# A change to a kernel

A Trainium2 kernel in raw Bass. Each change is traced through the code before it is run; then its result is given, and at the end why.

## The inputs

From the reference program:

~~~python
kernel_name = 'mk_adaln_ffn_d1_seqx_r4_936328'
_drawn_inputs = setup_inputs
def setup_inputs(seed: int=0):
    np.random.seed(seed)
    _w = jnp.asarray
    def _rec_inputs():
        import jax
        import jax.numpy as jnp
        _rk = jax.random.key(seed)
        x = -1.394e-06 + 0.9999 * jax.random.normal(jax.random.fold_in(_rk, 1), (16, 256, 512), jnp.float32)
        _lenS = 256 - jax.random.randint(jax.random.fold_in(_rk, 7), (16,), 0, max(1, 256 // 4) + 1, jnp.int32)
        _lenS2 = 256 - jax.random.randint(jax.random.fold_in(_rk, 8), (16,), 0, max(1, 256 // 4) + 1, jnp.int32)
        cond_2048 = -0.00499425 + 1.0058 * jax.random.normal(jax.random.fold_in(_rk, 11), (16, 512), jnp.float32)
        return (x, cond_2048)
    x, cond_2048 = _rec_inputs()
    def _L0_cond_setup():
        import jax, jax.numpy as jnp
        import numpy as np
        B, T, D = (16, 128, 512)
        key = jax.random.key(seed)
        k0, k1, k2, k3 = jax.random.split(key, 4)
        scale = 1.0 / np.sqrt(D)
        return {'initial_state': jax.random.normal(k0, (B, D), jnp.float32), 'inputs': jax.random.normal(k1, (B, T, D), jnp.float32), 'W_ih': jax.random.normal(k2, (D, 3 * D), jnp.float32) * scale, 'W_hh': jax.random.normal(k3, (D, 3 * D), jnp.float32) * scale, 'b_ih': jnp.zeros((3 * D,), jnp.float32), 'b_hh': jnp.zeros((3 * D,), jnp.float32)}
    _L0_cond_all = _L0_cond_setup()
    _L0_cond_in = {k: v for k, v in _L0_cond_all.items() if k in ('W_ih', 'W_hh', 'b_ih', 'b_hh')}
    del _L0_cond_all
    def _L0_ffn_setup():
        import jax, jax.numpy as jnp
        import numpy as np
        TOP_K = 2
        key = jax.random.key(seed)
        ks = jax.random.split(key, 5)
        B, T, D, E, H = (4, 512, 512, 8, 352)
        s = 1.0 / np.sqrt(D)
        sh = 1.0 / np.sqrt(H)
        return {'x': jax.random.normal(ks[0], (B, T, D), dtype=jnp.float32), 'Wg': jax.random.normal(ks[1], (E, D), dtype=jnp.float32) * s, 'W1': jax.random.normal(ks[2], (E, H, D), dtype=jnp.float32) * s, 'W2': jax.random.normal(ks[3], (E, H, D), dtype=jnp.float32) * s, 'W3': jax.random.normal(ks[4], (E, D, H), dtype=jnp.float32) * sh}
    _L0_ffn_all = _L0_ffn_setup()
    _L0_ffn_in = {k: v for k, v in _L0_ffn_all.items() if k in ('Wg', 'W1', 'W2', 'W3')}
    del _L0_ffn_all
    return {'x': x, 'cond_2048': cond_2048, 'L0_cond_W_ih': _L0_cond_in['W_ih'], 'L0_cond_W_hh': _L0_cond_in['W_hh'], 'L0_cond_b_ih': _L0_cond_in['b_ih'], 'L0_cond_b_hh': _L0_cond_in['b_hh'], 'L0_ffn_Wg': _L0_ffn_in['Wg'], 'L0_ffn_W1': _L0_ffn_in['W1'], 'L0_ffn_W2': _L0_ffn_in['W2'], 'L0_ffn_W3': _L0_ffn_in['W3']}
def setup_inputs(seed=0):
    import zlib
    import numpy as np
    out = dict(_drawn_inputs(seed))
    spreads = {'L0_cond_b_ih': (0.0, 0.1), 'L0_cond_b_hh': (0.0, 0.323)}
    factors = {'cond_2048': 3.616}
    for name, (base, spread) in spreads.items():
        noise = np.random.default_rng([zlib.crc32(name.encode()), seed]).standard_normal(out[name].shape)
        drawn = base * np.exp(spread * noise) if base else spread * noise
        out[name] = jnp.asarray(drawn.astype(out[name].dtype))
    for name, factor in factors.items():
        out[name] = (out[name] * factor).astype(out[name].dtype)
    return out
~~~

## The kernel

This version passes the check below. Parts that the changes do not touch are left out, as marked.

~~~python
from contextlib import ExitStack
import concourse.bass as bass
from concourse import mybir
F32 = mybir.dt.float32
F32R = mybir.dt.float32r
F16 = mybir.dt.float16
I32 = mybir.dt.int32
U32 = mybir.dt.uint32
ALU = mybir.AluOpType
ACT = mybir.ActivationFunctionType
AX_X = mybir.AxisListType.X
RMAX = bass.bass_isa.ReduceOp.max
P = 128
def gru_moe_kernel(nc, x_feat, x_tok, h0_feat, w_hh, b_feat, w_gate, w_units, w_inproj, out):
    CHUNKS, _, K, CHUNK_TOK = x_feat.shape
    B = h0_feat.shape[2]
    D = K * P
    M = 3 * K
    E = w_gate.shape[2]
    UNITS = w_units.shape[0]
    HE = UNITS * P // E
    WI = w_inproj.shape[0]
    MW = M // WI
    NTOK = CHUNKS * CHUNK_TOK
    T = NTOK // B
    BS = 4
    BTOK = BS * B
    UNITS_X = NTOK // P
    GS = P // B
    GROUPS = NTOK // P
    CAP = NTOK
    SLOTS = CAP // P
    DUMMY = E * SLOTS
    TILES = (2 * NTOK + E * (P - 1)) // P
    FULL = -((E * (P - 1) - 2 * NTOK) // P)
    NOBODY = 1 << 20
    HB = 3
    PARTS = ((0, 0), (0, 1), (1, 0))
    assert GS == 8 and E == 8 and HE == 352 and TILES == 71 and FULL == 57
    FIRST = 52
    CYCLE = 4
    MAIN_TILES = (T - FIRST) // CYCLE
    MAG_AT = tuple((5 * e, 5 * e + 1, 5 * e + 2) for e in range(7)) + ((41, 42, 38),)
    HIGH_AT = tuple((5 * e + 5, 5 * e + 6, 5 * e + 7) for e in range(7)) + ((45, 47, 49),)
    ORDER = ((0, 1, 2),) * 7 + ((1, 0, 2),)
    RAW_SLOT = (7, 6, 5, 6, 7, 6, 7, 7)
    RAW_AFTER = {3: 1, 4: 0, 5: 3, 6: 4, 7: 6}
    OUT_AT = (12, 22, 32, 42)
    def base(j):
        return FIRST + CYCLE * j
    def stage(j):
        return (j + 7) // 2 if j < FULL else GROUPS
    BLOCKS = T // BS
    BATCH = M // 2
    def batch_at(t):
        i, s = divmod(t, BS)
        return [("G", 2 * (i + 1) + s - 2)] if s >= 2 and i + 1 < BLOCKS else []
    def blocks(t):
        work = [("P1", e) for e in range(E) if t == max(MAG_AT[e]) + 1]
        work += [("P2", e) for e in range(E) if t == max(MAG_AT[e]) + 2]
        if t // GS + 1 < UNITS_X and t % GS < 2:
            work += [("X1" if t % GS == 0 else "X2", t // GS + 1)]
        work += batch_at(t)
        j, s = divmod(t - FIRST, CYCLE)
        if j >= 0:
            before = [("T", j - 1)], [("D0", j - 1)], [("D1", j - 1)], []
            work += ([("A", j)], [("B", j)], [], [])[s] + (before[s] if j else [])
        if t >= FIRST - 3 and s == 1:
            work += [("E", j + 1)]
        g, s = divmod(t - GS, GS)
        if g >= 0 and s in (2, 3):
            work += [("R1" if s == 2 else "R2", g)]
        if (t + 1 - FIRST) % CYCLE == 0 and t + 1 >= FIRST:
            work += [("X", (t + 1 - FIRST) // CYCLE)]
        return work
    main = [b for t in range(T) for b in blocks(t)]
    LAST = GROUPS - 1
    tail = [("R1", LAST)]
    for j in range(MAIN_TILES, TILES + 2):
        if j < TILES:
            tail += [("A", j)]
        if j + 1 < TILES:
            tail += [("E", j + 1), ("X", j + 1)]
        if j == MAIN_TILES:
            tail += [("R2", LAST)]
        if j - 2 >= MAIN_TILES - 1:
            tail += [("D0", j - 2), ("D1", j - 2)]
        if j < TILES:
            tail += [("B", j)]
        if j - 1 < TILES:
            tail += [("T", j - 1)]
    TR_NO = {b: n for n, b in enumerate([b for b in main + tail if b[0] in ("T", "R1")
                                              or b[0] == "X" and b[1] <= MAIN_TILES])}
    ROUTED_BEFORE_A, BATCH_BEFORE_B, B_BEFORE_BATCH = {}, {}, {}
    routed, odd_batch, tile_b, tile_a = 0, 1, 0, 0
    A_BEFORE_R = {}
    for b in main + tail:
        if b[0] == "R1":
            A_BEFORE_R[b[1]] = tile_a
        elif b[0] == "R2" and b[1] < LAST:
            routed = b[1] + 1
        elif b[0] == "A":
            ROUTED_BEFORE_A[b[1]] = routed
            tile_a = b[1] + 1
        elif b[0] == "B":
            BATCH_BEFORE_B[b[1]] = odd_batch
            tile_b = b[1] + 1
        elif b[0] == "G" and b[1] % 2:
            B_BEFORE_BATCH[b[1]] = tile_b
            odd_batch = b[1]
    GRU = "R HN R_HN N_PRE Z N_H Z_NH H_HI H_NEW H_LO".split()
    FFN = "GATE HID MAG EXP UP_SCALE DOWN_SCALE HID_LO".split()
    ROUTE = "SCORE TOP INDEX INDEX_F HOT_0 HOT_1 PAIRS GAP RANK COUNT PICK POS POS_I BASE".split()
    def gru(t, name):
        return len(GRU) * t + GRU.index(name) + 1
    def ffn(j, name):
        return len(FFN) * j + FFN.index(name) + 1
    def route(g, name):
        return len(ROUTE) * g + ROUTE.index(name) + 1
    UP1, UP2, UP3 = 0, 2 * K * HE, 4 * K * HE
    WCOLS = UP3 + 2 * HB * D
    SLOT = WCOLS // 2
    RAW2, RAW3 = K * HE, 2 * K * HE
    with ExitStack() as ctx:
        def sb(name, shape, dt=F32):
            return ctx.enter_context(nc.sbuf_tensor(name, shape, dt))
        def ps(name, shape, dt=F32):
            return ctx.enter_context(nc.psum_tensor(name, shape, dt))
        def sem(name):
            return ctx.enter_context(nc.semaphore(name))
        ident = sb("ident", [P, P], F16)
        earlier = sb("earlier", [P, P], F16)
        ones = sb("ones", [P, P], F16)
        iota_e = sb("iota_e", [P, E])
        row_i = sb("row_i", [P, 1], I32)
        row_no = sb("row_no", [P, 1])
        whh = sb("whh", [P, 2, K, M * P], F16)
        bias = sb("bias", [P, 2, M])
        gi_bias = sb("gi_bias", [P, M])
        bhn = sb("bhn", [P, K, B])
        wg_raw = sb("wg_raw", [P, K, E])
        wg_scaled = sb("wg_scaled", [P, K, E])
        wg = sb("wg", [P, K, E, 2], F16)
        mags = sb("mags", [P, 12])
        sc = sb("sc", [P, 12])
        h_now = sb("h_now", [P, 2, K, B])
        hlog = sb("hlog", [P, 2, K, 2, P], F16)
        rpre = sb("rpre", [P, K, B])
        zpre = sb("zpre", [P, K, B])
# ... lines 150 to 164 left out
        def place(slot, lo, hi):
            return spare[:, slot * SLOT + lo:slot * SLOT + hi]
# ... lines 167 to 169 left out
        WORK = 4 * D
        work = sb("work", [P, WORK // 4 + 2 * HE + HB * P])
        cols = [0]
        def part(n):
            cols[0] += n
            return work[:, cols[0] - n:cols[0]]
        ysc_0 = part(D)
        sig = part(HE)
# ... lines 178 to 186 left out
        def x_slot(j):
            return 0 if j <= MAIN_TILES else (j - MAIN_TILES) % 2
        def y_slot(j):
            return 0 if j < MAIN_TILES else (j + 1 - MAIN_TILES) % 2
        asum = sb("asum", [P, 2])
        hexp = sb("hexp", [P, 1])
# ... lines 193 to 209 left out
        RING = 8
# ... lines 211 to 243 left out
        h_tok = nc.dram_tensor("h_tok", [NTOK, 2 * D], F16, kind="Internal").ap()
        meta = nc.dram_tensor("meta", [(DUMMY + 1) * P, 2], F32, kind="Internal").ap()
# ... lines 246 to 248 left out
        gz_ps = ps("gz_ps", [P, K, 2, B])
        a_ps = ps("a_ps", [P, 512])
        b_ps = ps("b_ps", [P, 512])
        gi_ps = ps("gi_ps", [P, 512])
        y_ps = ps("y_ps", [P, 512])
        tr_ps = ps("tr_ps", [P, 1024], F16)
        BATCH_BANKS = (gi_ps, b_ps)
        def route_ps(g):
            return a_ps if g < LAST else gi_ps
        small_loaded = sem("small_loaded")
        whh_loaded = [sem(f"whh_loaded_{k}") for k in range(K)]
# ... lines 260 to 265 left out
        consts = sem("consts")
        setup = sem("setup")
        whh_mag = sem("whh_mag")
        mags_summed = sem("mags_summed")
# ... lines 270 to 303 left out
        tr_mm = sem("tr_mm")
        tr_taken = sem("tr_taken")
        score_mm = sem("score_mm")
        rank_mm = sem("rank_mm")
        route_ops = sem("route_ops")
# ... lines 309 to 327 left out
        SC_W, SC_H, SC_G, SC_PW, SC_PH, SC_PG, SC_IH, SC_INV, SC_GAP = range(9)
        SC_SEED, SC_MINUS = 10, 11
        def scale(i):
            return sc[:, i:i + 1]
        def inverse(j, i):
            return tsc[:, j % 4, i:i + 1]
        def h_parts(t):
            g, s = divmod(t, GS)
            return hlog[:, g % 2, :, :, s * B:(s + 1) * B]
        def raw_in(e, w):
            if e == E - 1:
                return (place(7, RAW3, RAW3 + RAW2), place(7, 0, RAW2), work[:, 0:HB * D])[w]
            return place(RAW_SLOT[e], *((0, RAW2), (RAW2, RAW3), (RAW3, SLOT))[w])
        def split_out(e, w, i):
            at, size = ((UP1, UP2 // 2), (UP2, UP2 // 2), (UP3, HB * D))[w]
            return wexp[:, e, at + i * size:at + (i + 1) * size]
        def weights(e, w, i):
            at, size = ((UP1, UP2 // 2), (UP2, UP2 // 2), (UP3, HB * D))[w]
            return wexp[:, bass.ds(e, 1), at + i * size:at + (i + 1) * size]
        def wi_raw(p):
            n = MW * K * P
            return spare[:, 2 * SLOT + p * n:2 * SLOT + (p + 1) * n]
        RAW_DMAS = [[16 * n for n in (u, u, HB)] for u in
                    (((e + 1) * HE - 1) // P - e * HE // P + 1 for e in range(E))]
        TURNED = y_ps[0:3, 0:P]
        SPREAD = y_ps[:, P:P + 3]
        X_TURNED = gi_ps[0:1, BATCH * BTOK:BATCH * BTOK + P]
        X_SPREAD = gi_ps[:, 0:1]
        N_BIAS, N_CONSTS, N_SETUP = 2, 21, 64
        block = ctx.enter_context(nc.Block())
        @block.sync
        def _(sp):
            def load_x(u):
                if u:
                    sp.wait_ge(x_lo, u)
                c, at = divmod(u * P, CHUNK_TOK)
                sp.dma_start(x_raw[:], x_feat[c][:, :, at:at + P]).then_inc(x_loaded, 16)
# ... lines 365 to 382 left out
            def load_raw(t):
                for e, before in RAW_AFTER.items():
                    for w in range(3):
                        if e < E - 1 and t == HIGH_AT[before][w] + 2:
                            sp.wait_ge(prep_lo, 3 * before + w + 1)
                            load_units(e, w)
                        elif e == E - 1 and w < 2 and t == HIGH_AT[before][2] + 2:
                            sp.wait_ge(prep_lo, 3 * (before + 1))
                            load_units(e, w)
                        elif e == E - 1 and w == 2 and t == MAG_AT[before][2] + 1:
                            sp.wait_ge(prep_mag, 3 * (before + 1))
                            load_units(e, w)
            def tile_of(j):
                g = stage(j)
                sp.wait_ge(list_ready, g + 1)
                return sp.value_load(tile_list[j:j + 1, g:g + 1], min_val=0, max_val=DUMMY)
            def load_meta(j, v):
                sp.wait_ge(meta_stored, 32 * (min(stage(j), LAST) + 1))
                if j >= RING:
                    sp.wait_ge(y_added, 16 * (j - RING + 1))
                sp.dma_start(mt[:, j % RING], meta[bass.ds(v * P, P), :]).then_inc(mt_loaded[j % RING], 16)
            def load_scales(j, v):
                if j >= 4:
                    sp.wait_ge(ffn_ops, ffn(j - 4, "DOWN_SCALE"))
                elif j == 0:
                    sp.wait_ge(prep_scale, E)
                sp.dma_start(tsc[:, j % 4], etab[:, bass.ds((v >> 5) & 7, 1), :].rearrange("p o n -> p (o n)")
                             ).then_inc(tsc_loaded[j % 4], 16)
            def take_up(j):
                v = tile_of(j)
                load_meta(j, v)
                load_scales(j, v)
            def store_rows(g):
                sp.wait_ge(tr_taken, TR_NO["R1", g] + 1)
                sp.dma_start(h_tok[g * P:(g + 1) * P], xrow[:]).then_inc(h_stored, 16)
            load_x(0)
# ... lines 419 to 451 left out
        def _(pool):
            G = nc.gpsimd
            n_list = [0]
            def chain(ins):
                n_list[0] += 1
                ins.then_inc(list_ops, 1)
                pool.wait_ge(list_ops, n_list[0])
            def gather(j):
# ... lines 460 to 466 left out
                elif j:
                    last = j - 1 if j <= MAIN_TILES else j - 2
                    pool.wait_ge(tr_mm, TR_NO["X", last] + 1)
                else:
                    pool.wait_ge(prep_mag, 3 * E)
                pool.indirect_dma_start(
# ... lines 473 to 475 left out
            def add_rows(j):
                pool.wait_ge(y_taken, j + 1)
                if j:
                    pool.wait_ge(y_added, 16 * j)
                else:
                    pool.wait_ge(out_ready, 16 * len(OUT_AT))
                pool.indirect_dma_start(
                    out=out, out_offset=bass.IndirectOffsetOnAxis(ap=mt[:, j % RING, 0:1].bitcast(I32), axis=0),
                    in_=ysc[y_slot(j)], in_offset=None, compute_op=ALU.add,
                    bounds_check=NTOK - 1, oob_is_err=False).then_inc(y_added, 16)
            def append(g):
                pool.wait_ge(route_ops, route(g, "POS_I"))
                pool.wait_ge(probs, 2 * (g + 1))
                if g == 0:
                    pool.wait_ge(meta_filled, 16)
                for i in range(2):
                    pool.indirect_dma_start(
                        out=meta, out_offset=bass.IndirectOffsetOnAxis(ap=pos_i[:, i:i + 1], axis=0),
                        in_=meta_sb[:, g, i], in_offset=None,
                        bounds_check=DUMMY * P - 1, oob_is_err=False).then_inc(meta_stored, 16)
            def grow(g):
                grown = scan[:, 0, E + 1:2 * E + 1]
                if g < GROUPS:
# ... lines 499 to 502 left out
                    chain(G.tensor_tensor(fill[:], fill[:], done[:], ALU.add))
                else:
                    chain(G.tensor_scalar(grown, fill[:], 0.0, None, ALU.is_gt))
                for i in range(3):
# ... lines 507 to 573 left out
        def _(act):
            S = nc.scalar
            def x_magnitude(u):
                act.wait_ge(x_loaded, 16 * (u + 1))
                if u > 1:
                    act.wait_ge(x_measured, u - 1)
                elif u:
                    act.wait_ge(x_max, 1)
                if u >= 3:
                    act.wait_ge(h_stored, 16 * (u - 2))
                S.activation(xrow[:, 0:K * P], x_raw[:].rearrange("p k t -> p (k t)"), ACT.Abs,
                             accum_out=x_sum[:]).then_inc(x_mag, 1)
            def x_high(u):
                act.wait_ge(x_scaled, u + 1)
                if u:
                    act.wait_ge(gi_mm, 4 * u)
                S.activation(xs[:, 0], x_raw[:], ACT.Copy, scale=x_sc[:]).then_inc(x_hi, 1)
            def wi_magnitude(p):
                act.wait_ge(wi_loaded[p], 16)
                if p:
                    act.wait_ge(wi_mag, p)
                else:
                    act.wait_ge(whh_mag, K)
                S.activation(prep_junk, wi_raw(p), ACT.Abs, accum_out=wi_sum[:, p:p + 1]).then_inc(wi_mag, 1)
            def wi_high(p):
                act.wait_ge(wi_scaled, p + 1)
                S.activation(wih[:, p, 0], wi_raw(p), ACT.Copy, scale=wi_sc[:, p:p + 1]).then_inc(wi_hi, 1)
            def prep(t):
                for e in range(E):
                    if t in MAG_AT[e]:
                        w = MAG_AT[e].index(t)
                        act.wait_ge(raw_loaded[e][w], RAW_DMAS[e][w])
                        if e:
                            act.wait_ge(prep_measured, e)
                        if t:
                            act.wait_ge(prep_mag, sum(a < t for at in MAG_AT for a in at))
                        else:
                            act.wait_ge(wi_mag, WI)
                        raw = raw_in(e, w)
                        S.activation(xgt[:, 0:raw.shape[1]], raw, ACT.Abs, accum_out=prep_sum[:, w:w + 1]
                                     ).then_inc(prep_mag, 1)
                    if t in HIGH_AT[e]:
# ... lines 616 to 618 left out
                        if i == 0:
                            if e == 0:
                                act.wait_ge(setup, N_SETUP)
                            if e == 2:
                                act.wait_ge(wi_lo, WI)
# ... lines 624 to 630 left out
            def seed(gh, values, seeded):
                S.activation(gh[:], values.unsqueeze(2).to_broadcast([P, K, 2, B]), ACT.Copy,
                             scale=scale(SC_SEED)).then_inc(seeded, 1)
            def gi_of(t, gate):
                i, at = t // BS, t % BS * B
                if t % BS == 0:
                    act.wait_ge(gi_taken, WI * i + 2 + gate)
                return gi[:, i % 2, gate * K:(gate + 1) * K, at:at + B]
            def gru_acts(t):
# ... lines 640 to 649 left out
                S.activation(zs[:], zpre[:], ACT.Sigmoid, scale=scale(SC_MINUS)).then_inc(sig_z, 1)
                if t + 1 < T and (t + 1) % BS:
                    seed(gz_ps, gi_of(t + 1, 1), z_seeded)
            def gate_sigmoid(j):
                act.wait_ge(a_mm, j + 1)
                act.wait_ge(tsc_loaded[j % 4], 16 * (j // 4 + 1))
                if j:
                    act.wait_ge(hid_mag, j)
                S.activation(sig[:], a_ps[:, 0:HE], ACT.Sigmoid, scale=inverse(j, 0)).then_inc(sig_a, 1)
            def magnitude(j):
                act.wait_ge(ffn_ops, ffn(j, "HID"))
                S.activation(mag_junk, hid[:], ACT.Abs, accum_out=asum[:, j % 2:j % 2 + 1]
                             ).then_inc(hid_mag, 1)
            def hidden_hi(j):
                act.wait_ge(ffn_ops, ffn(j, "UP_SCALE"))
                if j:
                    act.wait_ge(tr_mm, TR_NO["T", j - 1] + 1)
                S.activation(hid16[:, 0, 0:HE], hid[:], ACT.Copy, scale=hscale[:, 0:1]).then_inc(hid_hi, 1)
            def take_turned(j):
                act.wait_ge(tr_mm, TR_NO["T", j] + 1)
                if j:
                    act.wait_ge(d_mm, j)
                S.copy(hidT[:].rearrange("p c t -> p (c t)"), tr_ps[:, 0:2 * HB * P]).then_inc(tr_taken, 1)
            def take_x(j):
                if j:
                    act.wait_ge(b_mm, j if j <= MAIN_TILES else j - 1)
                dst = xT[x_slot(j)].rearrange("p c t -> p (c t)")
                if j <= MAIN_TILES:
                    act.wait_ge(tr_mm, TR_NO["X", j] + 1)
                    S.copy(dst, tr_ps[:]).then_inc(tr_taken, 1)
                else:
                    act.wait_ge(x_mm, j - MAIN_TILES)
                    S.copy(dst, gn_bank[:].bitcast(F16)).then_inc(x_taken, 1)
            def take_rows(g):
                act.wait_ge(tr_mm, TR_NO["R1", g] + 1)
                if g:
                    act.wait_ge(h_stored, 16 * g)
                act.wait_ge(x_mag, min(g + 3, UNITS_X))
                S.copy(xrow[:], tr_ps[:]).then_inc(tr_taken, 1)
            def take_y(j):
                act.wait_ge(d_mm, j + 1)
                if j:
                    act.wait_ge(y_added, 16 * (j if j < MAIN_TILES else j - 1))
                S.activation(ysc[y_slot(j)], y_ps[:], ACT.Copy, scale=yscale[:, j % 2:j % 2 + 1]
                             ).then_inc(y_taken, 1)
            def probabilities(g):
                act.wait_ge(route_ops, route(g, "GAP"))
                for i in range(2):
                    S.activation(meta_sb[:, g, i, 1:2], gap[:], ACT.Sigmoid,
                                 scale=sc[:, SC_GAP + i:SC_GAP + i + 1]).then_inc(probs, 1)
# ... lines 700 to 711 left out
            x_magnitude(1)
            act.wait_ge(setup, N_SETUP)
            act.wait_ge(gates_open, 1)
            seed(gr_ps, gi_of(0, 0), r_seeded)
            seed(gn_ps, bhn[:], n_seeded)
            seed(gz_ps, gi_of(0, 1), z_seeded)
            for t in range(T):
# ... lines 719 to 741 left out
                prep(t)
                if t + 1 < T and (t + 1) % BS == 0:
                    seed(gz_ps, gi_of(t + 1, 1), z_seeded)
            take_rows(LAST)
            for j in range(MAIN_TILES, TILES):
# ... lines 747 to 749 left out
                if j > MAIN_TILES:
                    take_y(j - 2)
                else:
                    probabilities(LAST)
                take_turned(j - 1)
# ... lines 755 to 760 left out
        def _(dve):
            V = nc.vector
            n_setup = [0]
            def chain(ins):
                n_setup[0] += 1
                ins.then_inc(setup, 1)
                dve.wait_ge(setup, n_setup[0])
            def exponents(bits, exp, sums):
                chain(V.tensor_scalar(bits, sums.bitcast(I32), 0x7F800000, None, ALU.bitwise_and))
                return V.tensor_scalar(exp, bits, 2.0 ** -23, 87.0, ALU.mult, ALU.max)
            def largest(top, diag, turned, n):
                chain(V.tensor_reduce(top[0:n], turned, AX_X, ALU.max))
                return V.tensor_scalar(diag[0:n, 0:n], ident[0:n, 0:n], top[0:n, 0:1], None, ALU.mult)
            def scales(pw, s, spread):
                chain(V.tensor_scalar(pw.bitcast(I32), spread, 2.0 ** 23, None, ALU.mult))
                chain(V.tensor_scalar(s.bitcast(I32), spread, -(2.0 ** 23), float((127 + 14 + 127) << 23),
                                      ALU.mult, ALU.add))
            def x_measure(u):
                dve.wait_ge(x_mag, u + 1)
                if u > 1:
                    dve.wait_ge(x_turned, u - 1)
                exponents(x_bits[:], x_exp[:], x_sum[:]).then_inc(x_measured, 1)
            def x_largest(u):
                dve.wait_ge(x_turned, u)
                if u > 1:
                    dve.wait_ge(x_spread, u - 1)
                largest(x_top, x_diag, X_TURNED, 1).then_inc(x_topped, 1)
            def x_scale(u):
                if u:
                    dve.wait_ge(x_spread, u)
                    scales(x_pw[:], x_sc[:], X_SPREAD)
                    chain(V.tensor_scalar(gi_inv[:, u % 2], wi_pw[:], 2.0 ** -28, x_pw[:], ALU.mult, ALU.mult))
                else:
                    dve.wait_ge(x_max, 1)
                    powers(x_pw[:], x_sc[:], x_max_sb[:])
                dve.sem_inc(x_scaled, 1)
            def x_low(u):
                dve.wait_ge(x_hi, u + 1)
                V.scalar_tensor_tensor(out=xs[:, 1], in0=x_raw[:], scalar=x_sc[:], in1=xs[:, 0],
                                       op0=ALU.mult, op1=ALU.subtract).then_inc(x_lo, 1)
            def wi_scale(p):
                dve.wait_ge(wi_max, p + 1)
                powers(wi_pw[:, p:p + 1], wi_sc[:, p:p + 1], wi_max_sb[:, p:p + 1])
                chain(V.tensor_scalar(gi_inv[:, 0, p:p + 1], wi_pw[:, p:p + 1], 2.0 ** -28, x_pw[:],
                                      ALU.mult, ALU.mult))
                dve.sem_inc(wi_scaled, 1)
            def wi_low(p):
                dve.wait_ge(wi_hi, p + 1)
                V.scalar_tensor_tensor(out=wih[:, p, 1], in0=wi_raw(p), scalar=wi_sc[:, p:p + 1], in1=wih[:, p, 0],
                                       op0=ALU.mult, op1=ALU.subtract).then_inc(wi_lo, 1)
            def take_batch(n):
                i, q = divmod(n, 2)
                dve.wait_ge(gi_mm, n + 1)
                for a in range(2):
                    p = 2 * q + a
                    m = MW * p
                    V.scalar_tensor_tensor(
                        out=gi[:, i % 2, m:m + MW],
                        in0=BATCH_BANKS[q][:, a * MW * BTOK:(a + 1) * MW * BTOK].rearrange("p (m t) -> p m t", t=BTOK),
                        scalar=gi_inv[:, i // 2 % 2, p:p + 1],
                        in1=gi_bias[:, m:m + MW].unsqueeze(2).to_broadcast([P, MW, BTOK]),
                        op0=ALU.mult, op1=ALU.add).then_inc(gi_taken, 1)
            def powers(pw, s, mag):
                chain(V.tensor_scalar(mag, mag, 2.0 ** -40, None, ALU.max))
                chain(V.tensor_scalar(pw.bitcast(I32), mag.bitcast(I32), 0x7F800000, None, ALU.bitwise_and))
                chain(V.tensor_scalar(s.bitcast(I32), pw.bitcast(I32), -1.0, float((127 + 14 + 127) << 23),
                                      ALU.mult, ALU.add))
            def prep(t):
                for e in range(E):
                    s = t - max(MAG_AT[e])
                    if s == 0:
                        dve.wait_ge(prep_mag, 3 * (e + 1))
# ... lines 833 to 836 left out
                    elif s == 2:
# ... lines 838 to 842 left out
                        chain(V.tensor_scalar(etab[:, e, 0:2], prep_pw[:, 0:2], 2.0 ** -14, scale(SC_IH),
                                              ALU.mult, ALU.mult))
                        V.tensor_scalar(etab[:, e, 2:4], prep_pw[:, 2:3].to_broadcast([P, 2]), 2.0 ** -28, None,
                                        ALU.mult).then_inc(prep_scale, 1)
                    if t - 1 in HIGH_AT[e]:
# ... lines 848 to 853 left out
            def gru_step(t):
                now, new = t % 2, (t + 1) % 2
                i, at = t // BS, t % BS * B
                gi_n = gi[:, i % 2, 2 * K:M, at:at + B]
                parts = h_parts(t)
                def after(name):
                    dve.wait_ge(gru_ops, gru(t, name))
                def op(ins):
                    ins.then_inc(gru_ops, 1)
                def halves(dst, gh):
                    op(V.tensor_reduce(dst, gh[:].rearrange("p k a b -> p k b a"), AX_X, ALU.add))
                if t % BS == 0:
                    dve.wait_ge(gi_taken, WI * (i + 1))
                dve.wait_ge(gh_ready, 3 * t + 1)
# ... lines 868 to 888 left out
                op(V.tensor_tensor(parts[:, :, 1], h_now[:, new], parts[:, :, 0], ALU.subtract))
            def route_op(g, name, ins, wait=True):
                ins.then_inc(route_ops, 1)
                if wait:
                    dve.wait_ge(route_ops, route(g, name))
            def choose(g):
                dve.wait_ge(score_mm, g + 1)
                route_op(g, "SCORE", V.tensor_reduce(
                    score[:], route_ps(g)[:, 0:2 * E].rearrange("p (e h) -> p e h", h=2), AX_X, ALU.add))
                route_op(g, "TOP", V.max(top[:], score[:]))
                route_op(g, "INDEX", V.max_index(top_i[:], top[:], score[:]))
                route_op(g, "INDEX_F", V.tensor_copy(top_f[:], top_i[:, 0:2]))
# ... lines 901 to 907 left out
            def take_ranks(g):
                dve.wait_ge(rank_mm, g + 1)
                route_op(g, "RANK", V.tensor_tensor(rank[:], route_ps(g)[:, 0:E], base_e[:], ALU.add), False)
                if g:
                    dve.wait_ge(list_ready, g)
                route_op(g, "COUNT", V.tensor_copy(count[:], route_ps(g)[:, E:2 * E]), False)
            def positions(g):
                dve.wait_ge(route_ops, route(g, "COUNT"))
                route_op(g, "PICK", V.tensor_tensor(pick[:], hot[:], rank[:].unsqueeze(1).to_broadcast([P, 2, E]),
                                                    ALU.mult))
                route_op(g, "POS", V.tensor_reduce(pos[:], pick[:], AX_X, ALU.add))
                if g:
                    dve.wait_ge(meta_stored, 32 * g)
                route_op(g, "POS_I", V.tensor_copy(pos_i[:], pos[:]), False)
                route_op(g, "BASE", V.tensor_tensor(base_e[:], base_e[:], count[:], ALU.add))
            def ffn_op(j, name, ins):
                ins.then_inc(ffn_ops, 1)
                dve.wait_ge(ffn_ops, ffn(j, name))
            def gate(j):
                dve.wait_ge(sig_a, j + 1)
                ffn_op(j, "GATE", V.scalar_tensor_tensor(out=hid[:], in0=a_ps[:, 0:HE], scalar=inverse(j, 0),
                                                         in1=sig[:], op0=ALU.mult, op1=ALU.mult))
            def hidden(j):
                dve.wait_ge(b_mm, j + 1)
                ffn_op(j, "HID", V.scalar_tensor_tensor(out=hid[:], in0=b_ps[:, 0:HE], scalar=inverse(j, 1),
                                                        in1=hid[:], op0=ALU.mult, op1=ALU.mult))
            def hidden_scale(j):
                mag = asum[:, j % 2:j % 2 + 1]
                dve.wait_ge(hid_mag, j + 1)
                ffn_op(j, "MAG", V.tensor_scalar(mag, mag, 2.0 ** -40, None, ALU.max))
                ffn_op(j, "EXP", V.tensor_scalar(hexp[:].bitcast(I32), mag.bitcast(I32), 0x7F800000, None,
                                                 ALU.bitwise_and))
                ffn_op(j, "UP_SCALE", V.tensor_scalar(hscale[:].bitcast(I32), hexp[:].bitcast(I32), -1.0,
                                                      float((127 + 14 + 127) << 23), ALU.mult, ALU.add))
                if j >= 2:
                    dve.wait_ge(y_taken, j - 1)
                ffn_op(j, "DOWN_SCALE", V.tensor_scalar(yscale[:, j % 2:j % 2 + 1], hexp[:],
                                                        mt[:, j % RING, 1:2], inverse(j, 2), ALU.mult, ALU.mult))
            def hidden_lo(j):
                dve.wait_ge(hid_hi, j + 1)
                ffn_op(j, "HID_LO", V.scalar_tensor_tensor(out=hid16[:, 1, 0:HE], in0=hid[:], scalar=hscale[:, 0:1],
                                                           in1=hid16[:, 0, 0:HE], op0=ALU.mult, op1=ALU.subtract))
# ... lines 950 to 952 left out
            assert n_setup[0] == N_BIAS
            chain(V.tensor_copy(bhn[:], bias[:, 1, 2 * K:M].unsqueeze(2).to_broadcast([P, K, B])))
            for e in range(E):
                chain(V.memset(iota_e[:, e:e + 1], float(e)))
# ... lines 957 to 960 left out
            dve.wait_ge(consts, 1)
            chain(V.tensor_copy(ident[:], square[:, 0]))
            chain(V.tensor_copy(earlier[:], square[:, 1]))
            chain(V.tensor_copy(row_no[:], row_i[:]))
            chain(V.tensor_reduce(mags[:, 5:6], h_now[:, 1].rearrange("p k b -> p (k b)"), AX_X, ALU.max,
                                  apply_absolute_value=True))
            chain(V.tensor_reduce(mags[:, 6:7], wg_raw[:].rearrange("p k e -> p (k e)"), AX_X, ALU.max,
                                  apply_absolute_value=True))
            chain(V.tensor_scalar(mags[:, 5:6], mags[:, 5:6], 1.0, None, ALU.max))
            assert n_setup[0] == N_CONSTS, n_setup
            x_scale(0)
            dve.wait_ge(whh_mag, K)
# ... lines 973 to 981 left out
            chain(V.tensor_scalar(scale(SC_MINUS), scale(SC_INV), -1.0, None, ALU.mult))
            first = h_parts(2 * GS - 1)
            chain(V.tensor_scalar(h_now[:, 0], h_now[:, 1], scale(SC_H), None, ALU.mult))
            chain(V.tensor_copy(first[:, :, 0], h_now[:, 0]))
            chain(V.tensor_tensor(first[:, :, 1], h_now[:, 0], first[:, :, 0], ALU.subtract))
            chain(V.tensor_scalar(wg_scaled[:], wg_raw[:], scale(SC_G), None, ALU.mult))
            chain(V.tensor_copy(wg[:, :, :, 0], wg_scaled[:]))
            chain(V.tensor_tensor(wg[:, :, :, 1], wg_scaled[:], wg[:, :, :, 0], ALU.subtract))
            x_low(0)
            for k in range(K):
                chain(V.tensor_scalar(whh[:, 0, k], whh_raw[:, k], scale(SC_W), None, ALU.mult))
            for k in range(K):
                chain(V.scalar_tensor_tensor(out=whh[:, 1, k], in0=whh_raw[:, k], scalar=scale(SC_W),
                                             in1=whh[:, 0, k], op0=ALU.mult, op1=ALU.subtract))
                wi_scale(k)
                if k:
                    wi_low(k - 1)
            assert n_setup[0] == N_SETUP, n_setup
            wi_low(WI - 1)
            take_batch(0)
            take_batch(1)
            x_measure(1)
            for t in range(T):
                gru_step(t)
                for work in batch_at(t):
                    take_batch(work[1])
                j, s = divmod(t - FIRST, CYCLE)
                if j >= 0:
                    if s == 0:
                        gate(j)
                    elif s == 1:
                        hidden(j)
                    elif s == 2:
                        hidden_scale(j)
                    else:
                        hidden_lo(j)
                if t >= GS:
                    g, s = divmod(t - GS, GS)
                    if s == 2:
                        choose(g)
                    elif s == 3:
                        take_ranks(g)
                    elif s == 4:
                        positions(g)
                prep(t)
                if t // GS + 1 < UNITS_X:
                    if t % GS == 0:
                        x_largest(t // GS + 1)
                    elif t % GS == 1:
                        x_scale(t // GS + 1)
                    elif t % GS == 5:
                        x_low(t // GS + 1)
                    elif t % GS == 7 and t // GS + 2 < UNITS_X:
                        x_measure(t // GS + 2)
            choose(LAST)
            for j in range(MAIN_TILES, TILES):
                gate(j)
                if j == MAIN_TILES:
                    take_ranks(LAST)
                    positions(LAST)
                hidden(j)
                hidden_scale(j)
                hidden_lo(j)
        @block.tensor
        def _(pe):
            def recur(t):
                h = h_parts(t - 1 if t else 2 * GS - 1)
                if t:
                    pe.wait_ge(gru_ops, gru(t - 1, "H_HI"))
                pe.wait_ge(r_seeded, t + 1)
                for j in range(K):
                    for k in range(K):
                        pe.matmul(gr_ps[:, j, 0], whh[:, 1, k, j * P:(j + 1) * P], h[:, k, 0],
                                  start=False, stop=False, skip_group_check=True)
                if t:
                    pe.wait_ge(gru_ops, gru(t - 1, "H_LO"))
                for j in range(K):
                    for k in range(K):
                        mm = pe.matmul(gr_ps[:, j], whh[:, 0, k, j * P:(j + 1) * P], h[:, k],
                                       start=False, stop=True, skip_group_check=True)
                mm.then_inc(gh_ready, 1)
                for dst, first, seeded in ((gn_ps, 2 * K, n_seeded), (gz_ps, K, z_seeded)):
                    pe.wait_ge(seeded, t + 1)
                    for j in range(K):
                        m = first + j
                        for k in range(K):
                            for i in range(2):
                                mm = pe.matmul(dst[:, j], whh[:, i, k, m * P:(m + 1) * P], h[:, k],
                                               start=False, stop=True, skip_group_check=True)
                    mm.then_inc(gh_ready, 1)
            def project(n):
                i, q = divmod(n, 2)
                pe.wait_ge(x_lo, i // 2 + 1)
                if n >= 2:
                    pe.wait_ge(gi_taken, 2 * (n - 1))
                if q and n > 1 and B_BEFORE_BATCH[n]:
                    pe.wait_ge(ffn_ops, ffn(B_BEFORE_BATCH[n] - 1, "HID"))
                if n >= 2 and not q and (i + 1) // 2 < UNITS_X:
                    pe.wait_ge(x_scaled, (i + 1) // 2 + 1)
                at = i % 2 * BTOK
                for m in range(BATCH):
                    p, b = divmod(q * BATCH + m, MW)
                    if n < 2 and b == 0:
                        pe.wait_ge(wi_lo, p + 1)
                    for c, (x_part, w_part) in enumerate(PARTS):
                        for k in range(K):
                            mm = pe.matmul(BATCH_BANKS[q][:, m * BTOK:(m + 1) * BTOK],
                                           wih[:, p, w_part, (b * K + k) * P:(b * K + k + 1) * P],
                                           xs[:, x_part, k, at:at + BTOK],
                                           start=(c == 0 and k == 0), stop=(c == 2 and k == K - 1))
                mm.then_inc(gi_mm, 1)
            experts = {}
            def expert_of(j):
                g = stage(j)
                pe.wait_ge(list_ready, g + 1)
                v = pe.value_load(tile_list[j:j + 1, g:g + 1], min_val=0, max_val=DUMMY)
                experts[j] = (v >> 5) & 7
            def up(j, w):
                if w == 0:
                    if j <= MAIN_TILES:
                        pe.wait_ge(tr_taken, TR_NO["X", j] + 1)
                    else:
                        pe.wait_ge(x_taken, j - MAIN_TILES)
                    if j:
                        pe.wait_ge(ffn_ops, ffn(j - 1, "GATE"))
                    else:
                        pe.wait_ge(prep_lo, 3 * E)
                    if ROUTED_BEFORE_A[j]:
                        pe.wait_ge(route_ops, route(ROUTED_BEFORE_A[j] - 1, "COUNT"))
                else:
                    if j:
                        pe.wait_ge(ffn_ops, ffn(j - 1, "HID"))
                    pe.wait_ge(gi_taken, 2 * (BATCH_BEFORE_B[j] + 1))
                dst = (a_ps, b_ps)[w][:, 0:HE]
                for i, (a, b) in enumerate(PARTS):
                    part = weights(experts[j], w, b).rearrange("p o (k h) -> p (o k) h", k=K)
                    for k in range(K):
                        mm = pe.matmul(dst, xT[x_slot(j)][:, a * K + k], part[:, k],
                                       start=(i == 0 and k == 0), stop=(i == 2 and k == K - 1))
                mm.then_inc((a_mm, b_mm)[w], 1)
            def turn_x(j):
                pe.wait_ge(x_gathered[j % 2], 16 * (j // 2 + 1))
                dst = tr_ps[:]
                if j > MAIN_TILES:
                    dst = gn_bank[:].bitcast(F16)
                    if j - 1 > MAIN_TILES:
                        pe.wait_ge(x_taken, j - 1 - MAIN_TILES)
                elif TR_NO["X", j]:
                    pe.wait_ge(tr_taken, TR_NO["X", j])
                for c in range(2 * K):
                    mm = pe.transpose(dst[:, c * P:(c + 1) * P], xg[x_slot(j)][:, c * P:(c + 1) * P], ident[:])
                mm.then_inc(tr_mm if j <= MAIN_TILES else x_mm, 1)
            def turn_hidden(j):
                pe.wait_ge(ffn_ops, ffn(j, "HID_LO"))
                if TR_NO["T", j]:
                    pe.wait_ge(tr_taken, TR_NO["T", j])
                for i in range(2):
                    for b in range(HB):
                        at = (i * HB + b) * P
                        mm = pe.transpose(tr_ps[:, at:at + P], hid16[:, i, b * P:(b + 1) * P], ident[:])
                mm.then_inc(tr_mm, 1)
            DOWN = [(i, b) for i in range(3) for b in range(HB)]
            def down(j, todo):
                if todo[0] == DOWN[0]:
                    pe.wait_ge(tr_taken, TR_NO["T", j] + 1)
                    if j:
                        pe.wait_ge(y_taken, j)
                parts = [weights(experts[j], 2, i).rearrange("p o (b d) -> p (o b) d", b=HB) for i in range(2)]
                for i, b in todo:
                    mm = pe.matmul(y_ps[:], hidT[:, PARTS[i][0] * HB + b], parts[PARTS[i][1]][:, b],
                                   start=((i, b) == DOWN[0]), stop=((i, b) == DOWN[-1]))
                if todo[-1] == DOWN[-1]:
                    mm.then_inc(d_mm, 1)
            def turn_rows(g):
                if TR_NO["R1", g]:
                    pe.wait_ge(tr_taken, TR_NO["R1", g])
                if A_BEFORE_R[g] and g < LAST:
                    pe.wait_ge(ffn_ops, ffn(A_BEFORE_R[g] - 1, "GATE"))
                if g and g < LAST:
                    pe.wait_ge(route_ops, route(g - 1, "COUNT"))
                if g == LAST:
                    pe.wait_ge(gru_ops, gru(T - 1, "H_LO"))
                    pe.wait_ge(gi_taken, WI * BLOCKS)
                h = hlog[:, g % 2]
                for i in range(2):
                    for k in range(K):
                        at = (i * K + k) * P
                        mm = pe.transpose(tr_ps[:, at:at + P], h[:, k, i], ident[:])
                mm.then_inc(tr_mm, 1)
                for i in range(2):
                    for k in range(K):
                        mm = pe.matmul(route_ps(g)[:, 0:2 * E], h[:, k, i],
                                       wg[:, k].rearrange("p e h -> p (e h)"),
                                       start=(i == 0 and k == 0), stop=(i == 1 and k == K - 1))
                mm.then_inc(score_mm, 1)
            def ranks(g):
                pe.wait_ge(route_ops, route(g, "PAIRS"))
                pe.matmul(route_ps(g)[:, 0:E], earlier[:], pairs[:], start=True, stop=True)
                pe.matmul(route_ps(g)[:, E:2 * E], ones[:], pairs[:], start=True, stop=True
                          ).then_inc(rank_mm, 1)
            def turn_exponents(e):
                pe.wait_ge(prep_measured, e + 1)
                if e:
                    pe.wait_ge(prep_scale, e)
                pe.matmul(TURNED, prep_exp[:], ident[:], start=True, stop=True).then_inc(prep_turned, 1)
            def spread_exponents(e):
                pe.wait_ge(prep_topped, e + 1)
                pe.matmul(SPREAD, ones[0:3, :], prep_diag[0:3, :], start=True, stop=True).then_inc(prep_spread, 1)
            def turn_x_exponent(u):
                pe.wait_ge(x_measured, u)
                pe.wait_ge(gi_taken, 8 * u - 6)
                pe.matmul(X_TURNED, x_exp[:], ident[:], start=True, stop=True).then_inc(x_turned, 1)
            def spread_x_exponent(u):
                pe.wait_ge(x_topped, u)
                pe.matmul(X_SPREAD, ones[0:1, :], x_diag[0:1, :], start=True, stop=True).then_inc(x_spread, 1)
            def run(work):
                kind, n = work[0], work[1]
                if kind == "P1":
                    turn_exponents(n)
                elif kind == "P2":
                    spread_exponents(n)
                elif kind == "X1":
                    turn_x_exponent(n)
                elif kind == "X2":
                    spread_x_exponent(n)
                elif kind == "E":
                    expert_of(n)
                elif kind == "A":
                    up(n, 0)
                elif kind == "B":
                    up(n, 1)
                elif kind == "T":
                    turn_hidden(n)
                elif kind == "X":
                    turn_x(n)
                elif kind == "D0":
                    down(n, DOWN[0:5])
                elif kind == "D1":
                    down(n, DOWN[5:9])
                elif kind == "R1":
                    turn_rows(n)
                elif kind == "R2":
                    ranks(n)
                else:
                    project(n)
            for n in range(2):
                project(n)
            pe.wait_ge(setup, N_CONSTS)
            for gh in (gr_ps, gn_ps, gz_ps):
                mm = pe.matmul(gh[:].rearrange("p k a b -> p (k a b)"), ident[:], ident[:], start=True, stop=True)
            mm.then_inc(gates_open, 1)
            pe.wait_ge(setup, N_SETUP)
            for t in range(T):
                recur(t)
                for work in blocks(t):
                    run(work)
            for work in tail:
                run(work)
def kernel(x, cond_2048, L0_cond_W_ih, L0_cond_W_hh, L0_cond_b_ih, L0_cond_b_hh,
           L0_ffn_Wg, L0_ffn_W1, L0_ffn_W2, L0_ffn_W3):
    import numpy as np
    import concourse.bacc as bacc
    from concourse import mybir as mb
    from concourse.bass_utils import run_bass_kernel_spmd
    x = np.asarray(x)
    B, T, D = x.shape
    K, M = D // P, 3 * D // P
    E, H, _ = np.asarray(L0_ffn_W1).shape
    STEPS, WI = 32, 4
    CHUNKS, TOK = T // STEPS, STEPS * B
    x_tok = np.ascontiguousarray(x.transpose(1, 0, 2)).reshape(T * B, D)
    x_feat = np.ascontiguousarray(x_tok.reshape(CHUNKS, TOK, K, P).transpose(0, 3, 2, 1))
    def feat(w):
        return np.ascontiguousarray(w.reshape(K, P, -1).transpose(1, 0, 2))
    w1, w2 = np.asarray(L0_ffn_W1).reshape(E * H, D), np.asarray(L0_ffn_W2).reshape(E * H, D)
    w3 = np.asarray(L0_ffn_W3).transpose(0, 2, 1).reshape(-1, P, D)
    def up_unit(w):
        return w.reshape(-1, P, K, P).transpose(0, 3, 2, 1).reshape(-1, P, K * P)
    w_units = np.ascontiguousarray(np.concatenate([up_unit(w1), up_unit(w2), w3], axis=2))
    w_ih = np.asarray(L0_cond_W_ih)
    w_inproj = np.ascontiguousarray(
        w_ih.reshape(K, P, WI, M // WI, P).transpose(2, 1, 3, 0, 4)).reshape(WI, P, -1)
    b_feat = np.ascontiguousarray(
        np.stack([np.asarray(L0_cond_b_ih), np.asarray(L0_cond_b_hh)]).reshape(2, M, P).transpose(2, 0, 1))
    arrays = {
        "x_feat": x_feat,
        "x_tok": x_tok,
        "h0_feat": feat(np.asarray(cond_2048).T),
        "w_hh": feat(np.asarray(L0_cond_W_hh)),
        "b_feat": b_feat,
        "w_gate": feat(np.asarray(L0_ffn_Wg).T),
        "w_units": w_units,
        "w_inproj": w_inproj,
    }
    nc = bacc.Bacc("TRN2", target_bir_lowering=False, num_devices=1, dynamic_dma_scratch_size=4096)
    args = [nc.dram_tensor(f"in_{n}", a.shape, mb.dt.from_np(a.dtype), kind="ExternalInput").ap()
            for n, a in arrays.items()]
    y = nc.dram_tensor("out_y", (T * B, D), mb.dt.float32, kind="ExternalOutput").ap()
    gru_moe_kernel(nc, *args, y)
    r = run_bass_kernel_spmd(nc, [{f"in_{n}": a for n, a in arrays.items()}], core_ids=[0])
    return np.ascontiguousarray(r.results[0]["out_y"].reshape(T, B, D).transpose(1, 0, 2))
~~~

## The check

Each version is built for the chip and then run in the instruction-level simulator with its race detector on. The run must end, and the outputs must be finite and agree with the reference within bounds. A version can fail by a data race, a semaphore race, a deadlock, NaN or inf, wrong values, a read of memory that it has not written, or a refusal by the build. The simulator fills memory that was never written with NaN and refuses most reads of bytes that still belong to an earlier tile.

## Change 1, to the kernel above

~~~diff
--- before.py
+++ after.py
@@ -46,6 +46,8 @@
     RAW_SLOT = (7, 6, 5, 6, 7, 6, 7, 7)
     RAW_AFTER = {3: 1, 4: 0, 5: 3, 6: 4, 7: 6}
     OUT_AT = (12, 22, 32, 42)
+    WARM_UNTIL = 48
+    WARM = 5
     def base(j):
         return FIRST + CYCLE * j
     def stage(j):
@@ -56,7 +58,8 @@
         i, s = divmod(t, BS)
         return [("G", 2 * (i + 1) + s - 2)] if s >= 2 and i + 1 < BLOCKS else []
     def blocks(t):
-        work = [("P1", e) for e in range(E) if t == max(MAG_AT[e]) + 1]
+        work = [("W", t)] if t < WARM_UNTIL and t % BS < 2 else []
+        work += [("P1", e) for e in range(E) if t == max(MAG_AT[e]) + 1]
         work += [("P2", e) for e in range(E) if t == max(MAG_AT[e]) + 2]
         if t // GS + 1 < UNITS_X and t % GS < 2:
             work += [("X1" if t % GS == 0 else "X2", t // GS + 1)]
@@ -1069,6 +1072,13 @@
                                 mm = pe.matmul(dst[:, j], whh[:, i, k, m * P:(m + 1) * P], h[:, k],
                                                start=False, stop=True, skip_group_check=True)
                     mm.then_inc(gh_ready, 1)
+            def keep_warm(rows_taken=0):
+                if rows_taken:
+                    pe.wait_ge(tr_taken, rows_taken)
+                bank = tr_ps[:].bitcast(F32)
+                for _ in range(WARM):
+                    pe.matmul(bank[:, 0:3 * P].rearrange("p (k t) -> p k t", t=P), ident[:],
+                              earlier[:].unsqueeze(1).to_broadcast([P, 3, P]), start=True, stop=True)
             def project(n):
                 i, q = divmod(n, 2)
                 pe.wait_ge(x_lo, i // 2 + 1)
@@ -1082,6 +1092,8 @@
                 for m in range(BATCH):
                     p, b = divmod(q * BATCH + m, MW)
                     if n < 2 and b == 0:
+                        if p:
+                            keep_warm()
                         pe.wait_ge(wi_lo, p + 1)
                     for c, (x_part, w_part) in enumerate(PARTS):
                         for k in range(K):
@@ -1196,7 +1208,9 @@
                 pe.matmul(X_SPREAD, ones[0:1, :], x_diag[0:1, :], start=True, stop=True).then_inc(x_spread, 1)
             def run(work):
                 kind, n = work[0], work[1]
-                if kind == "P1":
+                if kind == "W":
+                    keep_warm(max(n - 2, 0) // GS)
+                elif kind == "P1":
                     turn_exponents(n)
                 elif kind == "P2":
                     spread_exponents(n)
@@ -1224,9 +1238,9 @@
                     ranks(n)
                 else:
                     project(n)
+            pe.wait_ge(setup, N_CONSTS)
             for n in range(2):
                 project(n)
-            pe.wait_ge(setup, N_CONSTS)
             for gh in (gr_ps, gn_ps, gz_ps):
                 mm = pe.matmul(gh[:].rearrange("p k a b -> p (k a b)"), ident[:], ident[:], start=True, stop=True)
             mm.then_inc(gates_open, 1)
~~~

### Trace

**1. The diff, hunk by hunk.**
- Hunk 1 adds the constants `WARM_UNTIL = 48` and `WARM = 5`.
- Hunk 2 makes `blocks(t)` begin with `("W", t)` when `t < 48 and t % 4 < 2`, so the `main` list grows.
- Hunk 3 adds `keep_warm`: five matmuls into `tr_ps` viewed as F32, reading `ident` and `earlier`, with an optional wait on `tr_taken`.
- Hunk 4 calls it in `project`, for `n < 2`, at `p` = 1, 2 and 3.
- Hunk 5 dispatches `"W"` with `max(n - 2, 0) // GS`.
- Hunk 6 moves `pe.wait_ge(setup, N_CONSTS)` ahead of `project(0)`.

**2. Do the lists built from `main` shift?** `TR_NO` keeps only T, R1 and X up to `MAIN_TILES`. The `ROUTED_BEFORE_A` loop tests R1, R2, A, B and G. A `"W"` entry matches none of these, so all indices stay as they were. In `run`, the `"W"` branch comes first, so the final `else: project(n)` cannot catch it.

**3. Shapes and operands.** `tr_ps` is [128, 1024] F16, which is 2048 bytes. Bitcast to F32 it has 512 columns, and `bank[:, 0:384]` viewed as [128, 3, 128] covers 1536 bytes. The moving operand is `earlier` with a step-0 middle dim, 384 columns, under the limit of 512. Both operands are F16 in SBUF and the output is fp32 in PSUM, which the PSUM page of the Trainium skill requires of a non-transpose matmul.

Could the output straddle two banks? `down` already writes all 2048 bytes of `y_ps` in one matmul, and `tr_ps` is the next full-bank tensor. The lowest bank count for the printed tensors and the gate accumulators is eight, so `tr_ps` has a bank of its own. The allocation of `gr_ps` and `gn_bank` is left out. A step of 0 in a moving operand is an ordinary [step, count] pair; the Trainium skill does not name a rule against it.

**4. Who writes `ident` and `earlier` before the first read?** The first `keep_warm` is in `project(0)` at m=3, p=1. Both tensors are written by `chain(V.tensor_copy(ident[:], square[:, 0]))` and its neighbour, before `assert n_setup[0] == N_CONSTS`. The moved wait for 21 stands before `project(0)`, so both are complete. `earlier` is never rewritten in the printed lines.

**5. Can the moved wait deadlock the start?** `project(0)` already waits for `x_lo` ≥ 1. DVE issues `x_low(0)` after the 21 chained setup ops, each of which it waits for. Whatever lets `x_lo` reach 1 has therefore already taken `setup` to 21. No printed DVE wait before count 21 names a PE semaphore (`consts` is the visible one; lines 957 to 960 are left out). The wait adds no new cycle, and the gate-opening matmuls still come after it.

**6. `keep_warm` inside `project`.** `MW` = 3 and `BATCH` = 6. For n=0, p becomes 1 at m=3; for n=1, p is 2 at m=0 and 3 at m=3. Each sits before a `start=True` of a new group, after the previous m ended with `stop`. Its own `start=True` clears bits in `tr_ps`'s bank alone, so the groups in `gi_ps` and `b_ps` and the gate accumulators keep theirs. Nobody reads `tr_ps` at this stage: its printed readers all wait on `tr_mm`.

**7. Write against ACT's read in the loop.** R1 for g is at t = 10 + 8g: 10, 18, 26, 34, 42, 50. X 0 is at t = 51. W steps are 0, 1, 4, 5, ..., 44, 45, and W is first in its step.
- t=0 to 9: `rows_taken` is 0 (t=9 gives 7//8), and no R1 has been issued.
- t=12: 10//8 = 1, one R1 issued. t=13, 16 and 17 give 1 (17: 15//8).
- t=20: 18//8 = 2, with R1 at 10 and 18. t=25: 23//8 = 2.
- t=28: 26//8 = 3, with 10, 18 and 26.
- t=44 and 45: 42//8 = 43//8 = 5, with five issued.

R1 steps have t%4 = 2, so no W shares one. `TR_NO["R1", g]` = g for these, and take_rows(g) ends with `S.copy(xrow[:], tr_ps[:]).then_inc(tr_taken, 1)`. Each W after an R1 thus waits for exactly the copy that read that R1's rows. Overwrite and bank collision are both shut out.

**8. The other direction: may ACT copy warm data, or collide with warm writes?** `turn_rows(0)` has no wait, but follows the warm matmuls on PE. The TensorE page states that matmuls start and complete in program order. The eight transposes rewrite all 1024 F16 columns, and `tr_mm` rises on the last. ACT waits `TR_NO["R1", g] + 1`, so it sees only transposed rows, with every earlier warm matmul finished. An F16 transpose overwrites regardless of bits, so bits set by the warm matmuls are harmless. T and X blocks start at t ≥ 51 and write what they read: 768 or 1024 columns.

**9. Does the tighter wait deadlock?** Previously PE first waited on `tr_taken` itself at R1 1, t=18; now it does so at t=12, after `recur(12)`. ACT's loop body with the call is left out. If take_rows(g) sat at 8g+13, ACT would first need `recur(13)`, which is behind the W: a cycle.

The kept code bounds the place. X 0 at t=51 waits `tr_taken` ≥ `TR_NO["X", 0]` = 6, including take_rows(5), whose R1 is at t=50. Since `recur(52)` follows X 0, ACT must issue take_rows(5) before it depends on step 52, at most one step after R1. With the `GS`-periodic schedule, take_rows(0) falls by t=11, ahead of ACT's step 12.

**10. What take_rows itself awaits.** It waits `h_stored` 16g and `x_mag` min(g+3, 32). For g=0, x_mag 3 comes from x_magnitude(2), which DVE's `x_measure(2)` at t=7 already demands. For g=1, `h_stored` 16 needs `store_rows(0)`, which needs `tr_taken` 1, long past. For g=4, `h_stored` 64 needs the copy of g=3, which the W at t=36 has already required. The W matmuls signal nothing, so no semaphore count moves.

**11. Semaphores and values.** `tr_taken` is raised by ACT alone, in queue order, so no different increments can meet the new waits. The warm products are ident times a mask of finite values and are never consumed.

**12. Weighing.** The riskiest new access is the warm write to `tr_ps` at t=12, 20, 28, 36 and 44 against ACT's copy. `pe.wait_ge(tr_taken, rows_taken)` closes it with counts 1 to 5. What remains is the unseen place of take_rows, bounded by X 0's wait, and the build's view of the step-0 moving operand. The forecast is a pass.

Verdict before the run: it passes the check (chance of passing: 91 in 100).

### Result

The version passed the check. It also gave the right result on a Trainium2 chip.

## Why change 1 passed

A near version failed with a data race:

~~~text
PsumBankConflict: PSUM bank conflict (core 0): PE WRITE(a_ps) and the earlier DVE READ(a_ps) both use PSUM bank 3, partitions 0-31, and nothing orders them: the earlier instruction is DVE instruction #249 and engine PE is only synchronized with DVE instructions through #246.
Prior Instruction I-9937 : DVE TensorCopy out=[dt.float32@count_set:[[8, 128], [1, 8]]] in=[dt.float32@a_ps_set+8:[[512, 128], [1, 8]]]  update:S[route_ops]++1
[cut]
~~~

From that version to this one:

~~~diff
--- before.py
+++ after.py
@@ -1073,7 +1073,10 @@
                                                start=False, stop=True, skip_group_check=True)
                     mm.then_inc(gh_ready, 1)
-            def keep_warm():
+            def keep_warm(rows_taken=0):
+                if rows_taken:
+                    pe.wait_ge(tr_taken, rows_taken)
+                bank = tr_ps[:].bitcast(F32)
                 for _ in range(WARM):
-                    pe.matmul(a_ps[:, P:4 * P].rearrange("p (k t) -> p k t", t=P), ident[:],
+                    pe.matmul(bank[:, 0:3 * P].rearrange("p (k t) -> p k t", t=P), ident[:],
                               earlier[:].unsqueeze(1).to_broadcast([P, 3, P]), start=True, stop=True)
             def project(n):
@@ -1207,5 +1210,5 @@
                 kind, n = work[0], work[1]
                 if kind == "W":
-                    keep_warm()
+                    keep_warm(max(n - 2, 0) // GS)
                 elif kind == "P1":
                     turn_exponents(n)
~~~

The easiest break is a warm matmul touching a PSUM bank while another engine still reads it. Here the warm matmuls write `tr_ps`. Its only reader in the `W` steps, 0 to 45, is ACT's `S.copy(xrow[:], tr_ps[:]).then_inc(tr_taken, 1)`. `pe.wait_ge(tr_taken, rows_taken)` with `max(n - 2, 0) // GS` asks for exactly the R1 blocks already issued: 0 through t=9, 1 at t=12, 5 at t=44 and 45. R1 blocks stand at 10, 18, 26, 34, 42. In the other direction, PE's in-order matmuls finish before the R1 transposes that raise `tr_mm`.

The near version wrote `a_ps[:, P:4 * P]` with no wait. The message names DVE's TensorCopy from `a_ps_set+8` raising `route_ops`: the `COUNT` copy of `take_ranks`. At its likely first meeting, t=12, `recur(12)` has waited for `H_LO` of step 11, but DVE issues `take_ranks(0)` after that, in the same step. Nothing held PE behind the copy. The columns are disjoint, yet the message's rule is bank and partitions; the PSUM page states the same, by bank and quadrant. In the passing kernel, `pe.wait_ge(route_ops, route(g - 1, "COUNT"))` protects `a_ps` before the next routing matmuls. Moving to `tr_ps` removes the DVE reader, and the new wait covers the ACT one.

The trace in hindsight. Step 7 decided it, with step 8 for the reverse direction; the counts 0, 1, 2, 3 and 5 recount correctly. Step 9 rested on left-out lines: where ACT's loop calls `take_rows` is not printed, and its bound for the first rows assumes a periodic schedule. The result settles that no deadlock arises there, not the exact step. Step 3 left the step-0 moving operand and the bank allocation open; the build and both runs accept them. Step 5 left lines before `consts` unseen; the result settles that the moved wait does not hang.

To carry over. When filler matmuls are added to a PSUM bank in use, list every other engine that reads or writes any column of that bank around each insertion, and check that a wait covering each such engine's last issued access stands before the first write.
